# A change to a kernel

A Trainium2 kernel in raw Bass. Each change is traced through the code before it is run; then its result is given, and at the end why.

## The inputs

The reference program's inputs, by name, type and shape:

~~~text
L0_attn_x: float32 [1, 2048, 128]
L0_attn_Wqkv: float32 [128, 384]
L0_attn_bqkv: float32 [384]
L0_attn_Wout: float32 [128, 128]
L0_attn_bout: float32 [128]
L0_ffn_fast_b: float32 [16, 16]
L0_ffn_w_fc: float32 [512, 128]
L0_ffn_w_proj: float32 [128, 512]
L0_ffn_u: float32 [512, 16]
L0_ffn_v: float32 [16, 128]
L0_ffn_gate: float32 []
L1_attn_Wq: float32 [128, 128]
L1_attn_Wk: float32 [128, 128]
L1_attn_Wv: float32 [128, 128]
L1_attn_Wo: float32 [128, 128]
L1_ffn_wq: float32 [128, 128]
L1_ffn_wk: float32 [128, 128]
L1_ffn_wv: float32 [128, 128]
L1_ffn_wo: float32 [128, 128]
L1_ffn_w_router: float32 [128, 8]
L1_ffn_wg: float32 [8, 128, 384]
L1_ffn_wu: float32 [8, 128, 384]
L1_ffn_wd: float32 [8, 384, 128]
L1_ffn_g1: float32 [128]
L1_ffn_g2: float32 [128]
~~~

## The kernel

This version passes the check below. Parts that the changes do not touch are left out, as marked.

~~~python
from contextlib import ExitStack
import numpy as np
import concourse.bass as bass
from concourse import mybir
P = 128
S = 2048
T = S // P
H, D = 16, 8
HQ = 4
NQ = H // HQ
CH = 512
NC = S // CH
TC = CH // P
E = 8
# ... lines 15 to 18 left out
STACK = 8 * D
KROWS = 96
Q_PARTS = (0, 1, 2, 0, 1, 2, 0, 1)
K_PARTS = (0, 0, 0, 1, 1, 1, 2, 2)
SM_SCALE = float(1.0 / np.sqrt(D))
# ... lines 24 to 51 left out
READ = 58
# ... lines 53 to 55 left out
    _, cq, _, i, kc = UNITS[u]
# ... lines 57 to 84 left out
def first_bank(u, alone):
# ... lines 86 to 88 left out
class Chain:
    def __init__(self, eng, sem):
        self.eng, self.sem, self.n = eng, sem, 0
    def then(self, ins):
        self.n += 1
        ins.then_inc(self.sem, 1)
        self.eng.wait_ge(self.sem, self.n)
class Core:
    def __init__(self, nc, ctx):
        self.nc, self.ctx = nc, ctx
    def sb(self, name, shape, dt=F32):
        return self.ctx.enter_context(self.nc.sbuf_tensor(name, shape, dt))
    def sem(self, name):
        return self.ctx.enter_context(self.nc.semaphore(name))
    def dram(self, name, shape, dt):
        return self.nc.dram_tensor(name, shape, dt, kind="Internal").ap()
def fresh(eng, value, most):
    if value is None or isinstance(value, int):
        return value
    with eng.register() as reg:
        eng.reg_mov(reg, value)
        return eng.snap(reg, min_val=0, max_val=most)
# ... lines 111 to 116 stand in the diff
        @block.sync
        def _(sp):
            for dst, src in pairs[0::2]:
                sp.dma_start(dst, src).then_inc(landed, 16)
            sp.wait_ge(landed, 16 * len(pairs))
        @block.scalar
        def _(act):
            for dst, src in pairs[1::2]:
                act.dma_start(dst, src).then_inc(landed, 16)
def begin(nc, core, ps, c, x, others, weights, wo, wo_rows, w_fc, w_proj, fbT, v, uT, gate, fcT, projT):
    ident = c["ident"]
    G = F0 // P
    sums = core.sb("f0_sums", [P, G + 1])
    scale = core.sb("f0_scale", [P, G + 1])
# ... lines 131 to 134 left out
    w_landed, landed, wo_zeroed = core.sem("w_landed"), core.sem("landed"), core.sem("wo_zeroed")
    made, chain, tern_made, small = core.sem("const_made"), core.sem("f0_chain"), core.sem("f0_made"), core.sem("f0_small")
    turned, m1_moved, lowrank = core.sem("f0_turned"), core.sem("f0_m1_moved"), core.sem("f0_lowrank")
# ... lines 138 to 142 left out
        def _(sp):
            for dst, src in weights[0::2]:
                sp.dma_start(dst, src).then_inc(w_landed, 16)
            for dst, src in others[0::2]:
                sp.dma_start(dst, src).then_inc(landed, 16)
            sp.wait_ge(wo_zeroed, 1)
            for dst, src in wo_rows:
                sp.dma_start(dst, src).then_inc(landed, 16)
            sp.wait_ge(landed, 16 * (len(others) + len(wo_rows)))
            sp.wait_ge(w_landed, 16 * len(weights))
        @block.scalar
        def _(act):
            for dst, src in weights[1::2]:
                act.dma_start(dst, src).then_inc(w_landed, 16)
            for dst, src in others[1::2]:
                act.dma_start(dst, src).then_inc(landed, 16)
# ... lines 159 to 205 left out
        def _(pe):
            pe.wait_ge(w_landed, 16 * len(weights))
            pe.matmul(ps[0:RANK, 2, 0:P], fbT[:], v[:], start=True, stop=True).then_inc(small, 1)
            pe.wait_ge(made, 2)
            for y in range(2):
                pe.wait_ge(tern_made, y + 1)
                for g in range(G):
                    ins = pe.transpose(ps[:, y, g * P:(g + 1) * P], tern[:, y, g, :], ident[:])
                ins.then_inc(turned, 1)
            pe.wait_ge(m1_moved, 1)
            pe.matmul(ps[:, 3, :], m1[:], uT[:], start=True, stop=True).then_inc(lowrank, 1)
def norm_transpose(nc, core, ps, ident, tag, src, tok, cols, rms_gain=None, eps=1e-5):
    st = core.sb(f"{tag}_st", [P, T, 6])
    mv = core.sb(f"{tag}_mv", [P, T, 2])
    var = core.sb(f"{tag}_var", [P, T])
    root = core.sb(f"{tag}_root", [P, T])
    rstd = core.sb(f"{tag}_rstd", [P, T])
    chain = core.sem(f"{tag}_chain")
    var_ready, root_ready = core.sem(f"{tag}_var"), core.sem(f"{tag}_root")
    tok_ready, transposed, moved = core.sem(f"{tag}_tok"), core.sem(f"{tag}_tr"), core.sem(f"{tag}_moved")
    with nc.Block() as block:
# ... lines 227 to 251 left out
        def _(act):
            act.wait_ge(var_ready, 1)
            act.activation(root[:], var[:], ACT.Sqrt).then_inc(root_ready, 1)
            for n in range(NC):
                act.wait_ge(transposed, n + 1)
                act.copy(cols[:, n * CH:(n + 1) * CH], ps[:, n, :]).then_inc(moved, 1)
        @block.tensor
        def _(pe):
            for t in range(T):
                pe.wait_ge(tok_ready, t + 1)
                ins = pe.transpose(ps[:, t // TC, (t % TC) * P:(t % TC + 1) * P], tok[:, t, :], ident[:])
                if t % TC == TC - 1:
                    ins.then_inc(transposed, 1)
def split_parts(dve, ch, src, parts, rest):
    ch.then(dve.tensor_copy(parts[:, 0, :], src))
    ch.then(dve.tensor_tensor(rest, src, parts[:, 0, :], ALU.subtract))
    ch.then(dve.tensor_copy(parts[:, 1, :], rest))
    ch.then(dve.tensor_tensor(rest, rest, parts[:, 1, :], ALU.subtract))
    return dve.tensor_copy(parts[:, 2, :], rest)
def project_values(pe, ps, cols, wv, ready):
    for n in range(NC):
        for i in range(TC):
# ... lines 274 to 280 stand in the diff
    parts = core.sb("p0_parts", [P, 2, 3, S], BF16)
    biask = core.sb("p0_biask", [P, 1])
    relu = core.sb("ffn0_relu", [P, 2, G, CH])
    mm, moved, chain, v_ready, v_moved, kb, split, stored = (
        core.sem(f"p0_{n}") for n in ("mm", "moved", "chain", "v_ready", "v_moved", "kb", "split", "stored"))
    up, relued, squared, down, added, biased = (
        core.sem(f"ffn0_{n}") for n in ("up", "relued", "squared", "down", "added", "biased"))
    with nc.Block() as block:
        @block.tensor
        def _(pe):
            for x in range(2):
                for n in range(NC):
                    if x:
                        pe.wait_ge(moved, n + 1)
                    pe.matmul(ps[:, n, :], wqkv[:, x * P:(x + 1) * P], cols[:, n * CH:(n + 1) * CH],
                              start=True, stop=True).then_inc(mm, 1)
            project_values(pe, ps, cols, wqkv[:, 2 * P:3 * P], v_ready)
            for n in range(NC + 1):
# ... lines 299 to 306 left out
                if n:
# ... lines 308 to 313 left out
                    for i in range(TC):
                        for g in range(G):
                            ins = pe.matmul(ps[:, 4 + m % 2, i * P:(i + 1) * P], relu[:, m % 2, g, i * P:(i + 1) * P],
# ... lines 317 to 319 left out
        def _(act):
            act.wait_ge(kb, 1)
            for x in range(2):
                for n in range(NC):
                    act.wait_ge(mm, x * NC + n + 1)
                    act.activation(flat[:, x, n * CH:(n + 1) * CH], ps[:, n, :], ACT.Identity,
                                   bias=(biask[:] if x else bias[:, 0:1]),
                                   scale=(SM_SCALE if x else 1.0)).then_inc(moved, 1)
            for n in range(NC):
                if n >= 2:
                    act.wait_ge(down, n - 1)
                for g in range(G):
                    act.wait_ge(up, n * G + g + 1)
                    act.activation(relu[:, n % 2, g, :], ps[:, g, :], ACT.Relu).then_inc(relued, 1)
        @block.vector
        def _(dve):
# ... lines 336 to 339 left out
            dve.wait_ge(moved, NC)
            split_parts(dve, ch, flat[:, 0, :], parts[:, 0], rest[:]).then_inc(split, 1)
            for n in range(NC):
                dve.wait_ge(v_ready, n + 1)
                dve.tensor_tensor(values[:, n * TC:(n + 1) * TC, :],
                                  ps[:, 4 + n, :].rearrange("p (a b) -> p a b", a=TC),
                                  bias_v[:].rearrange("p (o b) -> p o b", o=1).to_broadcast([P, TC, P]), ALU.add
                                  ).then_inc(v_moved, 1)
            dve.wait_ge(biased, 1)
            for n in range(NC + 1):
                if n < NC:
                    dve.wait_ge(relued, (n + 1) * G)
                    dve.tensor_tensor(relu[:, n % 2], relu[:, n % 2], relu[:, n % 2], ALU.mult).then_inc(squared, 1)
                if n == 1:
                    dve.wait_ge(moved, 2 * NC)
                    split_parts(dve, ch, flat[:, 1, :], parts[:, 1], rest[:]).then_inc(split, 1)
                if n:
                    m = n - 1
                    sl = slice(m * TC, (m + 1) * TC)
                    dve.wait_ge(down, n)
                    dve.tensor_tensor(acc[:, sl, :], ps[:, 4 + m % 2, :].rearrange("p (a b) -> p a b", a=TC),
# ... lines 361 to 425 stand in the diff
    RC = HQ * TC
    part_max = core.sb(f"{tag}_pmax", [P, NC, RC, NC])
    neg_max = core.sb(f"{tag}_nmax", [P, NC, RC])
    max_parts = core.sb(f"{tag}_mparts", [P, NC, 2, RC], BF16)
    max_rows = core.sb(f"{tag}_mrows", [2 * RC, NC, P], BF16)
    dens = core.sb(f"{tag}_dens", [P, HQ * S // P])
    rdens = core.sb(f"{tag}_rdens", [P, HQ * S // P])
    rrows = core.sb(f"{tag}_rrows", [P, S])
    nothing = core.sb(f"{tag}_nothing", [P, 8])
    qs2 = qs[:].rearrange("p a h t -> p (a h t)")
    ks2 = ks[:].rearrange("p a h t -> p (a h t)")
    ctx2 = ctxu[:].rearrange("p a t -> p (a t)")
    QB = HQ * S
    max_dram, den_dram, rden_dram = scratch
    prepared, ticks, ticks_pool = core.sem(f"{tag}_prepared"), core.sem(f"{tag}_ticks"), core.sem(f"{tag}_ticks_pool")
    with nc.Block() as block:
        @block.vector
        def _(dve):
            dve.memset(part_max[:], FLOOR)
            dve.memset(ctxu[:, 0, :], 1.0)
# ... lines 446 to 452 stand in the diff
    neg_ready = core.sem(f"{tag}_neg_ready")
    chain = core.sem(f"{tag}_chain")
    rows_ready = core.sem(f"{tag}_rows_ready")
# ... lines 456 to 461 left out
    ctx_moved = core.sem(f"{tag}_ctx_moved")
# ... lines 463 to 465 left out
    last_scaled, projected = core.sem(f"{tag}_last_scaled"), core.sem(f"{tag}_projected")
    B0, O0 = 3, 7
    with nc.Block() as block:
# ... lines 469 to 482 stand in the diff
                             max_rows[:, cq, :]).then_inc(max_stored, 16)
                sp.wait_ge(max_stored, j * 16 * NC + 16 * (NC + cq + 1))
                sp.dma_start(qs[STACK:STACK + 2, bass.ds(buf, 1), :, cq * CH:(cq + 1) * CH],
                             max_dram[bass.ds(j, 1), cq].rearrange("o (a g i) q -> a o g (i q)", a=2, g=HQ)
                             ).then_inc(max_loaded[cq % 2], 16)
            def normalise(j):
                sp.wait_ge(ctx_moved, j * NC + 1)
                sp.dma_start(den_dram[bass.ds(j, 1)].rearrange("o g t -> (o g) t"),
                             ctx2[D:P:32, bass.ds(j * S, S)]).then_inc(den_out, 16)
# ... lines 492 to 499 left out
                for g in range(HQ):
                    sp.dma_start(rrows[32 * g:32 * g + 32, :],
                                 rden_dram[bass.ds(j, 1), g, :].to_broadcast([32, S])).then_inc(rden_in, 16)
            def body(j, ahead):
                maxima(j, j % 2, 1)
                if ahead:
                    sp.wait_ge(pv_done, j * NG + RING)
                    stage(j + 1, (j + 1) % 2)
                normalise(j)
                maxima(j, j % 2, 2)
# ... lines 510 to 516 stand in the diff
            body(NQ - 1, False)
            normalise(NQ)
        @block.tensor
        def _(pe):
            def first_unit(j, buf, u, alone):
# ... lines 522 to 538 left out
                ins = pe.matmul(ps[:, bank, 0:w], qs2[0:KROWS, bass.ds(buf * QB + g * S + cq * CH + i * P, P)],
                                ks2[0:KROWS, bass.ds(buf * QB + g * S + kc * CH, w)], start=True, stop=not diagonal)
                if diagonal:
                    ins = pe.matmul(ps[:, bank, w - P:w], c["identb"][:], c["future"][:], start=False, stop=True)
# ... lines 543 to 593 left out
            def project(q, n):
                for i in range(TC):
                    t = n * TC + i
                    ins = pe.matmul(ps[:, n, i * P:(i + 1) * P], ctxu[:, 1 + q, t * P:(t + 1) * P], wo[:, q, :],
                                    start=(q == 0 and i == 0), stop=(q == NQ - 1), skip_group_check=True)
                return ins
# ... lines 600 to 613 left out
        def _(act):
            def body(j):
                for k, (cq, t) in enumerate(GROUPS):
                    skip = max(0, t - TC * cq) * P
                    act.wait_ge(pv_done, j * NG + k + 1)
                    for g in range(HQ):
                        act.wait_ge(b_scored, j * HQ * NG + HQ * k + g + 1)
                        act.activation(probs[:, k % RING, g, skip:CH], ps[:, B0 + g, skip:CH],
                                       ACT.Exp).then_inc(exped, 1)
            with act.Fori(0, NQ) as j:
                body(j)
# ... lines 625 to 645 left out
        def _(dve):
# ... lines 647 to 693 left out
            dve.memset(nothing[:, 3:4], 0.0).then_inc(exped, HQ)
            dve.memset(nothing[:, 4:5], 0.0).then_inc(pv_done, RING)
            dve.memset(nothing[:, 5:6], 0.0).then_inc(ctx_moved, 1)
# ... lines 697 to 706 left out
            for n in range(NC):
                x = slice(n * CH, (n + 1) * CH)
                dve.tensor_tensor(ctxu[:, NQ, x], ctxu[:, NQ, x], rrows[:, x], ALU.mult).then_inc(last_scaled, 1)
            for n in range(NC):
                sl = slice(n * TC, (n + 1) * TC)
# ... lines 712 to 779 stand in the diff
                                             ("logits", "left", "pick", "first", "second", "ex"))
    best = core.sb("rt_best", [P, T])
    rank = core.sb("rt_rank", [P, T])
    best2 = core.sb("rt_best2", [P, T])
    tot = core.sb("rt_tot", [P, T])
    scored, chain, shifted, exped = core.sem("rt_scored"), core.sem("rt_chain"), core.sem("rt_shifted"), core.sem("rt_exped")
    def wide(x):
        return x[:].rearrange("p (t o) -> p t o", o=1).to_broadcast(shape)
    with nc.Block() as block:
        @block.tensor
        def _(pe):
            for t in range(T):
                ins = pe.matmul(ps[:, 0, t * E:(t + 1) * E], cols[:, t * P:(t + 1) * P], w_router[:], start=True, stop=True)
            ins.then_inc(scored, 1)
# ... lines 794 to 816 left out
        def _(act):
            act.wait_ge(shifted, 1)
            act.activation(ex[:], ex[:], ACT.Exp).then_inc(exped, 1)
def experts(nc, core, ps, ident, cols, wg, wu, wd, combine, rows_dram, acc, out):
    W = 2 * HID + HC * P
    UE = NC * HC
    G = 3
# ... lines 824 to 832 left out
    nothing = core.sb("moe_nothing", [P, 8])
# ... lines 834 to 836 left out
     down, weigh, added, back, summed, stored, c_split, final) = (core.sem(f"moe_{n}") for n in names)
# ... lines 838 to 841 left out
        pe.matmul(bank, high, x_high, start=first, stop=False)
        pe.matmul(bank, high, x_low, start=False, stop=False)
        return pe.matmul(bank, low, x_high, start=False, stop=last)
    with nc.Block() as block:
# ... lines 846 to 934 left out
        def _(pool):
            with pool.Fori(0, E // 2) as pair:
                e = pair * 2
                for u in range(2 * UE):
                    h_part = (slice(None), (u // HC) % 2, u % HC)
                    pool.wait_ge(high_made, e * UE + u + 1)
                    pool.tensor_tensor(h_low[h_part], hidden[:, u % G, :], h_high[h_part].bitcast(F32),
                                       ALU.subtract).then_inc(low_made, 1)
        @block.vector
        def _(dve):
# ... lines 945 to 968 left out
            with dve.Fori(0, E // 2) as pair:
                e = pair * 2
                for half in range(2):
                    for n in range(NC):
# ... lines 973 to 980 left out
                        if n == 1:
                            dve.wait_ge(placed[1 - half], pair * 48 + 48 * (half + 1))
                            split_weights(e + half + 2, 1 - half)
                            dve.wait_ge(spread_in[1 - half], pair * 16 + 16 * (half + 1))
                add(e, 2 * NC - 1)
            for n in range(NC):
                t = slice(n * TC, (n + 1) * TC)
                dve.wait_ge(back, n + 1)
                dve.tensor_tensor(acc[:, t, :], ps[:, n, :].rearrange("p (a b) -> p a b", a=TC), acc[:, t, :],
                                  ALU.add).then_inc(final, 1)
def build(nc, a, out):
    with ExitStack() as outer:
        core = Core(nc, outer)
        ps = outer.enter_context(nc.psum_tensor("psum", [P, 8, CH], F32))
        c = {"ident": core.sb("ident", [P, P]), "identb": core.sb("identb", [P, P], BF16),
             "future": core.sb("future", [P, P], BF16)}
        ident = c["ident"]
        x = core.sb("x", [P, T, P])
        xn = core.sb("xn", [P, T, P])
        cols = core.sb("cols", [P, S])
        values = core.sb("values", [P, T, P])
        hid = core.sb("hid", [P, T, P])
# ... lines 1003 to 1008 stand in the diff
        rows_dram = core.dram("combine_rows", (E, S), F32)
        def tokens(ap):
            return ap.rearrange("(t p) d -> p t d", p=P)
# ... lines 1012 to 1024 stand in the diff
            bout = w0.sb("bout", [P, P])
            with ExitStack() as early:
                e0 = Core(nc, early)
                wqkv, bias, bias_v = e0.sb("wqkv", [P, 3 * P]), e0.sb("bias", [P, 2]), e0.sb("bias_v", [P, P])
                w_fc, w_proj = e0.sb("w_fc", [P, F0 // P, P]), e0.sb("w_proj", [P, F0])
                fbT, v, uT, gate = e0.sb("fbT", [RANK, RANK]), e0.sb("v", [RANK, P]), e0.sb("uT", [RANK, F0]), e0.sb("gate", [P, 1])
                fcT, projT = e0.sb("fcT", [P, F0]), e0.sb("projT", [P, F0 // P, P])
                weights = [(w_fc[:], a["w_fc"].rearrange("(g p) d -> p g d", p=P)), (w_proj[:], a["w_proj"]),
                           (fbT[:], a["fast_bT"]), (v[:], a["v"]), (uT[:], a["uT"]),
                           (gate[:], a["gate"].partition_broadcast(P))]
                others = [(x[:], tokens(a["x"])), (wqkv[:], a["Wqkv"]), (bias[:], a["bqk"]),
                          (bias_v[:], a["bv"].partition_broadcast(P)), (bout[:], a["bout"].partition_broadcast(P))]
# ... lines 1037 to 1075 stand in the diff
            w_router, g2 = w2.sb("w_router", [P, E]), w2.sb("g2", [P, P])
            order, combine = w2.sb("order", [P, T, E]), w2.sb("combine", [P, T, E])
            s = w2.sem("hid_added")
            load(nc, w2, "l3", [
                (w_router[:], a["w_router"]),
                (g2[:], a["g2"].partition_broadcast(P)), (order[:], a["order"].partition_broadcast(P))])
            norm_transpose(nc, w2, ps, ident, "n3", hid, xn, cols, rms_gain=g2, eps=1e-6)
            with nc.Block() as block:
                @block.vector
                def _(dve):
                    dve.tensor_tensor(x[:], x[:], hid[:], ALU.add).then_inc(s, 1)
            route(nc, w2, ps, cols, w_router, order, combine)
            experts(nc, w2, ps, ident, cols, a["wg"], a["wu"], a["wd"], combine, rows_dram, x, out)
def shape_tables():
    t = np.arange(S, dtype=np.float32)
    f = (1.0 / 10000.0 ** (np.arange(0, D, 2, dtype=np.float32) / D)).astype(np.float32)
    ang = np.einsum("i,j->ij", t, f)
    cos, sin = np.cos(ang).T, np.sin(ang).T
    head = np.arange(P) % D
    sign_pairs = np.where(head % 2, 1.0, -1.0)[:, None].astype(np.float32)
# ... lines 1096 to 1101 stand in the diff
    import concourse.bacc as _bacc
    from concourse.bass_utils import run_bass_kernel_spmd as _run
    i = {k: np.asarray(v) for k, v in inputs.items()}
    head = np.arange(P)
    pairs = head ^ 1
    halves = head ^ (D // 2)
# ... lines 1108 to 1129 left out
~~~

## The check

Each version is built for the chip and then run in the instruction-level simulator with its race detector on. The run must end, and the outputs must be finite and agree with the reference within bounds. A version can fail by a data race, a semaphore race, a deadlock, NaN or inf, wrong values, a read of memory that it has not written, or a refusal by the build. The simulator fills memory that was never written with NaN and refuses most reads of bytes that still belong to an earlier tile.

## Change 1, to the kernel above

~~~diff
--- before.py
+++ after.py
@@ -111,6 +111,22 @@
 def wait_apart(eng, sem, value, ticks):
     eng.wait_ge(sem, value)
     eng.sem_inc(ticks, 1)
+def stage_parts(sp, stack, which, x, parts_dram, j, buf, staged):
+    columns = bass.ds(buf * HQ * S, HQ * S)
+    for r, part in enumerate(which):
+        sp.dma_start(stack[r * D:(r + 1) * D, columns].rearrange("d (h t) -> d h t", h=HQ),
+                     parts_dram[x, part, bass.ds(j * HQ * D, HQ * D), :].rearrange("(h d) t -> d h t", h=HQ)
+                     ).then_inc(staged, 16)
+def clear_maxima(sp, stack, buf, staged):
+    columns = bass.ds(buf * HQ * S, HQ * S)
+    sp.dma_start(stack[STACK:STACK + 2, columns], stack[STACK + 2:STACK + 4, columns]).then_inc(staged, 16)
+def store_and_stage_first(sp, c, parts, parts_dram, split, each, stored, staged):
+    for x, (name, which) in enumerate((("qs", Q_PARTS), ("ks", K_PARTS))):
+        sp.wait_ge(split, each * (x + 1))
+        sp.dma_start(parts_dram[x].rearrange("a p t -> p a t"), parts[:, x]).then_inc(stored, 16)
+        sp.wait_ge(stored, 16 * (x + 1))
+        stage_parts(sp, c[name][:].rearrange("p a h t -> p (a h t)"), which, x, parts_dram, 0, 0, staged)
+    clear_maxima(sp, c["qs"][:].rearrange("p a h t -> p (a h t)"), 0, staged)
 def load(nc, core, tag, pairs):
     landed = core.sem(f"{tag}_landed")
     with nc.Block() as block:
@@ -274,7 +290,7 @@
             t = n * TC + i
             ins = pe.matmul(ps[:, 4 + n, i * P:(i + 1) * P], cols[:, t * P:(t + 1) * P], wv, start=True, stop=True)
         ins.then_inc(ready, 1)
-def qkv_and_ffn(nc, core, ps, cols, wqkv, bias, bias_v, values, parts_dram, fcT, projT, bout, acc):
+def qkv_and_ffn(nc, core, ps, c, cols, wqkv, bias, bias_v, values, parts_dram, fcT, projT, bout, acc, staged):
     G = F0 // P
     flat = core.sb("p0_qk", [P, 2, S])
     rest = core.sb("p0_rest", [P, S])
@@ -361,65 +377,8 @@
                                       acc[:, sl, :], ALU.add).then_inc(added, 1)
         @block.sync
         def _(sp):
-            for x in range(2):
-                sp.wait_ge(split, x + 1)
-                sp.dma_start(parts_dram[x].rearrange("a p t -> p a t"), parts[:, x]).then_inc(stored, 16)
-            sp.wait_ge(stored, 32)
-def qkv_rope(nc, core, ps, tag, cols, wq, wqr, wk, wkr, wv, cos, sin, values, finish, k_scale, parts_dram=None,
-             out=None):
-    flat = out if out is not None else core.sb(f"{tag}_qk", [P, 2, S])
-    turn = core.sb(f"{tag}_turn", [P, S])
-    mm, used, chain = core.sem(f"{tag}_mm"), core.sem(f"{tag}_used"), core.sem(f"{tag}_chain")
-    vmm, split, stored = core.sem(f"{tag}_vmm"), core.sem(f"{tag}_split"), core.sem(f"{tag}_stored")
-    vmoved = core.sem(f"{tag}_vmoved")
-    parts = core.sb(f"{tag}_parts", [P, 2, 3, S], BF16) if parts_dram is not None else None
-    with nc.Block() as block:
-        @block.tensor
-        def _(pe):
-            for x, (w, wr) in enumerate(((wq, wqr), (wk, wkr))):
-                for n in range(NC):
-                    u = x * NC + n
-                    if u >= 2:
-                        pe.wait_ge(used, 2 * (u - 1))
-                    for y, ww in enumerate((w, wr)):
-                        ins = pe.matmul(ps[:, 2 * (u % 2) + y, :], ww, cols[:, n * CH:(n + 1) * CH],
-                                        start=True, stop=True)
-                    ins.then_inc(mm, 1)
-            project_values(pe, ps, cols, wv, vmm)
-        @block.vector
-        def _(dve):
-            ch = Chain(dve, chain)
-            for x in range(2):
-                s = k_scale if x else 1.0
-                for n in range(NC):
-                    u = x * NC + n
-                    sl = slice(n * CH, (n + 1) * CH)
-                    dve.wait_ge(mm, u + 1)
-                    dve.scalar_tensor_tensor(out=flat[:, x, sl], in0=ps[:, 2 * (u % 2), :], scalar=s,
-                                             in1=cos[:, sl], op0=ALU.mult, op1=ALU.mult).then_inc(used, 1)
-                    dve.scalar_tensor_tensor(out=turn[:, sl], in0=ps[:, 2 * (u % 2) + 1, :], scalar=s,
-                                             in1=sin[:, sl], op0=ALU.mult, op1=ALU.mult).then_inc(used, 1)
-                dve.wait_ge(used, 2 * NC * (x + 1))
-                ch.then(dve.tensor_tensor(flat[:, x, :], flat[:, x, :], turn[:], ALU.add))
-                if finish == "relu":
-                    ch.then(dve.tensor_scalar(flat[:, x, :], flat[:, x, :], 0.0, None, ALU.max))
-                else:
-                    split_parts(dve, ch, flat[:, x, :], parts[:, x], turn[:]).then_inc(split, 1)
-                    dve.wait_ge(split, x + 1)
-        @block.scalar
-        def _(act):
-            for n in range(NC):
-                act.wait_ge(vmm, n + 1)
-                act.copy(values[:, n * TC:(n + 1) * TC, :],
-                         ps[:, 4 + n, :].rearrange("p (a b) -> p a b", a=TC)).then_inc(vmoved, 1)
-        if parts_dram is not None:
-            @block.sync
-            def _(sp):
-                for x in range(2):
-                    sp.wait_ge(split, x + 1)
-                    sp.dma_start(parts_dram[x].rearrange("a p t -> p a t"), parts[:, x]).then_inc(stored, 16)
-                sp.wait_ge(stored, 32)
-def attention(nc, core, ps, tag, parts_dram, values, c, ctxu, scratch, wo, base, out):
+            store_and_stage_first(sp, c, parts, parts_dram, split, 1, stored, staged)
+def attention(nc, core, ps, tag, parts_dram, values, c, ctxu, scratch, wo, base, out, staged):
     qs, ks = c["qs"], c["ks"]
     probs = core.sb(f"{tag}_probs", [P, RING, HQ, CH])
     vq = core.sb(f"{tag}_vq", [P, T, HQ, 32])
@@ -446,7 +405,6 @@
             dve.memset(vq[:], 0.0).then_inc(prepared, 1)
             dve.wait_ge(prepared, 1)
             dve.memset(vq[:, :, :, D:D + 1], 1.0)
-    staged = core.sem(f"{tag}_staged")
     v_placed = core.sem(f"{tag}_v_placed")
     a_scored = core.sem(f"{tag}_a_scored")
     a_free = core.sem(f"{tag}_a_free")
@@ -469,14 +427,9 @@
         @block.sync
         def _(sp):
             def stage(j, buf):
-                for x, (stack, which) in enumerate(((qs2, Q_PARTS), (ks2, K_PARTS))):
-                    for r, part in enumerate(which):
-                        sp.dma_start(
-                            stack[r * D:(r + 1) * D, bass.ds(buf * QB, QB)].rearrange("d (h t) -> d h t", h=HQ),
-                            parts_dram[x, part, bass.ds(j * HQ * D, HQ * D), :].rearrange("(h d) t -> d h t", h=HQ)
-                        ).then_inc(staged, 16)
-                sp.dma_start(qs2[STACK:STACK + 2, bass.ds(buf * QB, QB)],
-                             qs2[STACK + 2:STACK + 4, bass.ds(buf * QB, QB)]).then_inc(staged, 16)
+                stage_parts(sp, qs2, Q_PARTS, 0, parts_dram, j, buf, staged)
+                stage_parts(sp, ks2, K_PARTS, 1, parts_dram, j, buf, staged)
+                clear_maxima(sp, qs2, buf, staged)
             def maxima(j, buf, cq):
                 sp.wait_ge(rows_ready, j * NC + cq + 1)
                 sp.dma_start(max_dram[bass.ds(j, 1), cq].rearrange("o r q -> (o r) q"),
@@ -510,7 +463,6 @@
                 maxima(j, j % 2, 3)
                 if ahead:
                     maxima(j + 1, (j + 1) % 2, 0)
-            stage(0, 0)
             maxima(0, 0, 0)
             with sp.Fori(0, NQ - 1) as j:
                 body(j, True)
@@ -712,68 +664,264 @@
                 dve.wait_ge(projected, n + 1)
                 dve.tensor_tensor(out[:, sl, :], ps[:, n, :].rearrange("p (a b) -> p a b", a=TC), base[:, sl, :],
                                   ALU.add).then_inc(chain, 1)
-def linear_attention(nc, core, ps, ident, qk, values, wo, blocks, acc):
-    ktok = core.sb("la_ktok", [P, T, P])
-    ones = core.sb("la_ones", [P, 1])
-    vk = core.sb("la_vk", [P, P])
-    kden = core.sb("la_kden", [P, P])
-    ksum = core.sb("la_ksum", [P, 1])
-    den = core.sb("la_den", [P, S])
-    rden = core.sb("la_rden", [P, S])
-    att = core.sb("la_att", [P, S])
-    names = ("turned", "moved", "summed", "chain", "weights", "applied", "normed", "projected", "ones", "added")
-    turned, moved, summed, chain, weights, applied, normed, projected, ones_made, added = (core.sem(f"la_{n}") for n in names)
+def layer1_front(nc, core, ps, c, sooner, later, second_tables, wo_heads, wo_rows, wl, wf, tables, by_token, g1, blocks, heads,
+                 x, xn, hid, cols, values, parts_dram, staged):
+    ident = c["ident"]
+    st, mv = core.sb("n1_st", [P, T, 6]), core.sb("n1_mv", [P, 2, T, 2])
+    var, root, rstd = core.sb("n1_var", [P, 2, T]), core.sb("n1_root", [P, 2, T]), core.sb("n1_rstd", [P, 2, T])
+    q_lin = core.sb("q_lin", [P, S])
+    k_lin = core.sb("k_lin", [P, T, P])
+    v_lin = core.sb("v_lin", [P, T, P + 1])
+    TURNS, RESTS = 3, 4
+    flat, turn = core.sb("flat", [P, TURNS, CH]), core.sb("turn", [P, TURNS, CH])
+    rest = core.sb("rest", [P, RESTS, CH])
+    parts = core.sb("parts1", [P, 2, 3, S], BF16)
+    ksum, kv = core.sb("ksum", [P, 1]), core.sb("kv", [P, P + H])
+    den = core.sb("den", [P, T, H])
+    names = ("sooner", "later", "tables", "wo_zeroed", "ones", "chain", "var", "root", "tok", "transposed", "moved",
+             "projected", "rotated", "added", "relued", "kv_projected", "v_lin_moved", "v_projected", "v_moved",
+             "part0", "part1", "part2", "rested", "rested2", "stored",
+             "summed", "kv_made", "applied", "normed", "turned", "ctx_moved", "out_projected", "out_added")
+    (sooner_in, later_in, tables_in, wo_zeroed, ones_made, chain, var_ready, root_ready, tok_ready, transposed, moved,
+     projected, rotated, added, relued, kv_projected, v_lin_moved, v_projected, v_moved,
+     part0, part1, part2, rested, rested2, stored,
+     summed, kv_made, applied, normed, turned, ctx_moved, out_projected, out_added) = (core.sem(f"f1_{n}") for n in names)
+    SOONER, LATER, TABLES = 16 * len(sooner), 16 * (len(later) + len(wo_rows)), 16 * len(second_tables)
+    NU2 = 2 * NC
+    halves = ps[:].rearrange("p b (a w) -> p (b a) w", a=2)
+    def chunk(n):
+        return slice(n * CH, (n + 1) * CH)
+    def tiles(n):
+        return slice(n * TC, (n + 1) * TC)
+    def pair(u):
+        return 4 + 2 * (u % 2)
+    def quad(n):
+        return 4 * (n % 2)
     with nc.Block() as block:
+        @block.sync
+        def _(sp):
+            for dst, src in sooner:
+                sp.dma_start(dst, src).then_inc(sooner_in, 16)
+            for dst, src in later:
+                sp.dma_start(dst, src).then_inc(later_in, 16)
+            sp.wait_ge(wo_zeroed, 1)
+            for dst, src in wo_rows:
+                sp.dma_start(dst, src).then_inc(later_in, 16)
+            sp.wait_ge(rotated, 2 * NC)
+            for dst, src in second_tables:
+                sp.dma_start(dst, src).then_inc(tables_in, 16)
+            store_and_stage_first(sp, c, parts, parts_dram, part2, NC, stored, staged)
+            sp.wait_ge(later_in, LATER)
+            sp.wait_ge(tables_in, TABLES)
         @block.tensor
         def _(pe):
-            for t in range(T):
-                ins = pe.transpose(ps[:, t // TC, (t % TC) * P:(t % TC + 1) * P], qk[:, 1, t * P:(t + 1) * P], ident[:])
-                if t % TC == TC - 1:
-                    ins.then_inc(turned, 1)
-            pe.wait_ge(ones_made, 1)
-            pe.wait_ge(moved, NC)
-            for t in range(T):
-                pe.matmul(ps[:, 4, 0:P], ktok[:, t, :], values[:, t, :], start=(t == 0), stop=(t == T - 1))
-            for t in range(T):
-                ins = pe.matmul(ps[:, 5, 0:1], ktok[:, t, :], ones[:], start=(t == 0), stop=(t == T - 1))
-            ins.then_inc(summed, 1)
-            pe.wait_ge(weights, 1)
-            for n in range(NC):
-                if n >= 1:
-                    pe.wait_ge(normed, n)
-                pe.matmul(ps[:, 6, :], kden[:], qk[:, 0, n * CH:(n + 1) * CH], start=True, stop=True)
-                pe.matmul(ps[:, 7, :], vk[:], qk[:, 0, n * CH:(n + 1) * CH], start=True, stop=True).then_inc(applied, 1)
-            for n in range(NC):
-                pe.wait_ge(normed, n + 1)
+            def transposes(y, tok, first_bank):
+                for t in range(T):
+                    pe.wait_ge(tok_ready, y * T + t + 1)
+                    ins = pe.transpose(ps[:, first_bank + t // TC, (t % TC) * P:(t % TC + 1) * P], tok[:, t, :], ident[:])
+                    if t % TC == TC - 1:
+                        ins.then_inc(transposed, 1)
+            def project(u, w, wt, x):
+                for y, ww in enumerate((w, wt)):
+                    ins = pe.matmul(ps[:, pair(u) + y, :], ww, cols[:, x], start=True, stop=True)
+                ins.then_inc(projected, 1)
+            transposes(0, xn, 0)
+            pe.wait_ge(sooner_in, SOONER)
+            for n in range(NC):
+                pe.wait_ge(moved, n + 1)
+                if n >= 2:
+                    pe.wait_ge(rotated, 2 * (n - 1))
+                project(n, wl[:, 0, :], wl[:, 1, :], chunk(n))
+            for n in range(NC):
+                if n == 1:
+                    pe.wait_ge(rotated, 2 * NC)
+                if n >= 2:
+                    pe.wait_ge(rotated, 2 * (NC + n - 1))
+                    pe.wait_ge(v_lin_moved, n - 1)
                 for i in range(TC):
                     t = n * TC + i
-                    ins = pe.matmul(ps[:, n, i * P:(i + 1) * P], att[:, t * P:(t + 1) * P], wo[:], start=True, stop=True)
-                ins.then_inc(projected, 1)
+                    ins = pe.matmul(ps[:, quad(n) + i, 0:3 * P], cols[:, t * P:(t + 1) * P],
+                                    wl[:, 2:5, :].rearrange("p a b -> p (a b)"), start=True, stop=True)
+                ins.then_inc(kv_projected, 1)
+            pe.wait_ge(rotated, 2 * (2 * NC - 1))
+            pe.wait_ge(v_lin_moved, NC - 1)
+            transposes(1, hid, 0)
+            pe.wait_ge(later_in, LATER)
+            pe.wait_ge(v_lin_moved, NC)
+            for u in range(NU2):
+                if u < NC:
+                    pe.wait_ge(moved, NC + u + 1)
+                pe.wait_ge(rotated, 2 * (2 * NC + max(0, u - 1)))
+                y = 2 * (u // NC)
+                project(u, wf[:, y, :], wf[:, y + 1, :], chunk(u % NC))
+            for n in range(NC):
+                for t in range(n * TC, (n + 1) * TC):
+                    ins = pe.matmul(ps[:, n, (t % TC) * P:(t % TC + 1) * P], cols[:, t * P:(t + 1) * P], wf[:, 4, :],
+                                    start=True, stop=True)
+                ins.then_inc(v_projected, 1)
+            pe.wait_ge(relued, 2 * NC)
+            pe.wait_ge(ones_made, 1)
+            pe.wait_ge(rotated, 2 * (2 * NC + NU2))
+            for t in range(T):
+                ins = pe.matmul(ps[:, 4, 0:P + 1], k_lin[:, t, :], v_lin[:, t, :], start=(t == 0), stop=(t == T - 1))
+            ins.then_inc(summed, 1)
+            pe.wait_ge(v_moved, NC)
+            pe.wait_ge(kv_made, 1)
+            for t in range(T):
+                ins = pe.matmul(halves[:, t, 0:P + H], q_lin[:, t * P:(t + 1) * P], kv[:], start=True, stop=True)
+                if t % TC == TC - 1:
+                    ins.then_inc(applied, 1)
+            for n in range(NC + 1):
+                if n < NC:
+                    pe.wait_ge(normed, n + 1)
+                    for i in range(TC):
+                        ins = pe.transpose(ps[:, 2 * n, i * P:(i + 1) * P], k_lin[:, n * TC + i, :], ident[:])
+                    ins.then_inc(turned, 1)
+                if n:
+                    pe.wait_ge(ctx_moved, n)
+                    for i in range(TC):
+                        t = (n - 1) * TC + i
+                        ins = pe.matmul(ps[:, 2 * n - 1, i * P:(i + 1) * P], cols[:, t * P:(t + 1) * P], wl[:, 5, :],
+                                        start=True, stop=True)
+                    ins.then_inc(out_projected, 1)
         @block.scalar
         def _(act):
+            def columns(y):
+                for n in range(NC):
+                    act.wait_ge(transposed, y * NC + n + 1)
+                    act.copy(cols[:, chunk(n)], ps[:, n, :]).then_inc(moved, 1)
+            act.wait_ge(var_ready, 1)
+            act.activation(root[:, 0], var[:, 0], ACT.Sqrt).then_inc(root_ready, 1)
+            columns(0)
+            for n in range(NC):
+                act.wait_ge(added, n + 1)
+                act.activation(q_lin[:, chunk(n)], q_lin[:, chunk(n)], ACT.Relu).then_inc(relued, 1)
+            act.wait_ge(var_ready, 2)
+            act.activation(root[:, 1], var[:, 1], ACT.Sqrt).then_inc(root_ready, 1)
+            for n in range(NC):
+                act.wait_ge(kv_projected, n + 1)
+                act.copy(v_lin[:, tiles(n), 0:P], ps[:, quad(n):quad(n) + TC, 2 * P:3 * P]).then_inc(v_lin_moved, 1)
+                act.wait_ge(added, NC + n + 1)
+                act.activation(k_lin[:, tiles(n), :], k_lin[:, tiles(n), :], ACT.Relu).then_inc(relued, 1)
+            columns(1)
+            for u in range(NU2 + 2):
+                if u < NU2:
+                    act.wait_ge(added, 2 * NC + u + 1)
+                    act.copy(parts[:, u // NC, 0, chunk(u % NC)], flat[:, u % TURNS, :]).then_inc(part0, 1)
+                if 1 <= u <= NU2:
+                    act.wait_ge(rested, u)
+                    act.copy(parts[:, (u - 1) // NC, 1, chunk((u - 1) % NC)], rest[:, (u - 1) % RESTS, :]).then_inc(part1, 1)
+                if u >= 2:
+                    act.wait_ge(rested2, u - 1)
+                    act.copy(parts[:, (u - 2) // NC, 2, chunk((u - 2) % NC)], rest[:, (u - 2) % RESTS, :]).then_inc(part2, 1)
+            for n in range(NC):
+                act.wait_ge(v_projected, n + 1)
+                act.copy(values[:, tiles(n), :], ps[:, n, :].rearrange("p (a b) -> p a b", a=TC)).then_inc(v_moved, 1)
             for n in range(NC):
                 act.wait_ge(turned, n + 1)
-                act.copy(ktok[:, n * TC:(n + 1) * TC, :],
-                         ps[:, n, :].rearrange("p (a b) -> p a b", a=TC)).then_inc(moved, 1)
+                act.copy(cols[:, chunk(n)], ps[:, 2 * n, :]).then_inc(ctx_moved, 1)
+        @block.gpsimd
+        def _(pool):
+            pool.memset(wo_heads[:], 0.0).then_inc(wo_zeroed, 1)
+            pool.memset(v_lin[:, :, P:P + 1], 1.0).then_inc(ones_made, 1)
+            def add_turned(m, out):
+                pool.wait_ge(rotated, 2 * (m + 1))
+                pool.tensor_tensor(out, out, turn[:, m % TURNS, :], ALU.add).then_inc(added, 1)
+            for n in range(NC):
+                add_turned(n, q_lin[:, chunk(n)])
+            for n in range(NC):
+                add_turned(NC + n, k_lin[:, tiles(n), :].rearrange("p a b -> p (a b)"))
+            for u in range(NU2 + 2):
+                if u < NU2:
+                    add_turned(2 * NC + u, flat[:, u % TURNS, :])
+                if u >= 2:
+                    v = u - 2
+                    pool.wait_ge(part1, v + 1)
+                    pool.tensor_tensor(rest[:, v % RESTS, :], rest[:, v % RESTS, :], parts[:, v // NC, 1, chunk(v % NC)],
+                                       ALU.subtract).then_inc(rested2, 1)
         @block.vector
         def _(dve):
             ch = Chain(dve, chain)
-            dve.memset(ones[:], 1.0).then_inc(ones_made, 1)
+            def statistics(y, src):
+                for t in range(T):
+                    last = dve.bn_stats(st[:, t, :], src[:, t, :])
+                ch.then(last)
+                for t in range(T):
+                    last = dve.bn_aggr(mv[:, y, t, :], st[:, t, :])
+                ch.then(last)
+            def rotate(m, out, plain, turned_form, cos, sin, scale):
+                if m >= TURNS:
+                    dve.wait_ge(added, m - TURNS + 1)
+                t = turn[:, m % TURNS, :]
+                if len(out.shape) == 4:
+                    t = t.rearrange("p (a h d) -> p a h d", a=TC, h=H)
+                for dst, src, table in ((out, plain, cos), (t, turned_form, sin)):
+                    if scale is None:
+                        dve.tensor_tensor(dst, src, table, ALU.mult).then_inc(rotated, 1)
+                    else:
+                        dve.scalar_tensor_tensor(out=dst, in0=src, scalar=scale, in1=table, op0=ALU.mult, op1=ALU.mult
+                                                 ).then_inc(rotated, 1)
+            statistics(0, x)
+            dve.tensor_scalar(var[:, 0], mv[:, 0, :, 1], 1e-5, None, ALU.add).then_inc(var_ready, 1)
+            dve.wait_ge(root_ready, 1)
+            ch.then(dve.reciprocal(rstd[:, 0], root[:, 0]))
+            for t in range(T):
+                dve.tensor_scalar(xn[:, t, :], x[:, t, :], mv[:, 0, t, 0:1], rstd[:, 0, t:t + 1],
+                                  ALU.subtract, ALU.mult).then_inc(tok_ready, 1)
+            dve.wait_ge(sooner_in, SOONER)
+            for n in range(NC):
+                dve.wait_ge(projected, n + 1)
+                rotate(n, q_lin[:, chunk(n)], ps[:, pair(n), :], ps[:, pair(n) + 1, :],
+                       tables[:, 0, chunk(n)], tables[:, 1, chunk(n)], None)
+            dve.wait_ge(tok_ready, T)
+            statistics(1, xn)
+            ch.then(dve.tensor_tensor(var[:, 1], mv[:, 1, :, 0], mv[:, 1, :, 0], ALU.mult))
+            dve.scalar_tensor_tensor(out=var[:, 1], in0=mv[:, 1, :, 1], scalar=1e-6, in1=var[:, 1],
+                                     op0=ALU.add, op1=ALU.add).then_inc(var_ready, 1)
+            dve.wait_ge(root_ready, 2)
+            ch.then(dve.reciprocal(rstd[:, 1], root[:, 1]))
+            for t in range(T):
+                dve.scalar_tensor_tensor(out=hid[:, t, :], in0=xn[:, t, :], scalar=rstd[:, 1, t:t + 1],
+                                         in1=g1[:], op0=ALU.mult, op1=ALU.mult).then_inc(tok_ready, 1)
+            for n in range(NC):
+                dve.wait_ge(v_lin_moved, n + 1)
+                four = slice(quad(n), quad(n) + TC)
+                plain, turned_form = (ps[:, four, y * P:(y + 1) * P].rearrange("p a (h d) -> p a h d", h=H) for y in range(2))
+                cos, sin = (by_token[:, y, tiles(n)].rearrange("p a (o d) -> p a o d", o=1).to_broadcast([P, TC, H, D])
+                            for y in range(2))
+                rotate(NC + n, k_lin[:, tiles(n), :].rearrange("p a (h d) -> p a h d", h=H), plain, turned_form, cos, sin, None)
+            dve.wait_ge(tables_in, TABLES)
+            for u in range(NU2 + 1):
+                if u < NU2:
+                    dve.wait_ge(projected, NC + u + 1)
+                    if u >= TURNS:
+                        dve.wait_ge(rested, u - TURNS + 1)
+                    rotate(2 * NC + u, flat[:, u % TURNS, :], ps[:, pair(u), :], ps[:, pair(u) + 1, :],
+                           tables[:, 0, chunk(u % NC)], tables[:, 1, chunk(u % NC)], SM_SCALE if u >= NC else None)
+                if u:
+                    v = u - 1
+                    dve.wait_ge(part0, v + 1)
+                    if v >= RESTS:
+                        dve.wait_ge(part2, v - RESTS + 1)
+                    dve.tensor_tensor(rest[:, v % RESTS, :], flat[:, v % TURNS, :], parts[:, v // NC, 0, chunk(v % NC)],
+                                      ALU.subtract).then_inc(rested, 1)
             dve.wait_ge(summed, 1)
-            ch.then(dve.tensor_copy(ksum[:], ps[:, 5, 0:1]))
-            ch.then(dve.tensor_tensor(vk[:], ps[:, 4, 0:P], blocks[:], ALU.mult))
-            dve.tensor_scalar(kden[:], blocks[:], ksum[:, 0:1], None, ALU.mult).then_inc(weights, 1)
-            for n in range(NC):
-                sl = slice(n * CH, (n + 1) * CH)
+            dve.wait_ge(later_in, LATER)
+            ch.then(dve.tensor_copy(ksum[:], ps[:, 4, P:P + 1]))
+            ch.then(dve.tensor_tensor(kv[:, 0:P], ps[:, 4, 0:P], blocks[:], ALU.mult))
+            dve.tensor_scalar(kv[:, P:], heads[:], ksum[:, 0:1], None, ALU.mult).then_inc(kv_made, 1)
+            for n in range(NC):
                 dve.wait_ge(applied, n + 1)
-                ch.then(dve.tensor_scalar(den[:, sl], ps[:, 6, :], 1e-6, None, ALU.add))
-                ch.then(dve.reciprocal(rden[:, sl], den[:, sl]))
-                dve.tensor_tensor(att[:, sl], ps[:, 7, :], rden[:, sl], ALU.mult).then_inc(normed, 1)
-            for n in range(NC):
-                sl = slice(n * TC, (n + 1) * TC)
-                dve.wait_ge(projected, n + 1)
-                dve.tensor_tensor(acc[:, sl, :], ps[:, n, :].rearrange("p (a b) -> p a b", a=TC), acc[:, sl, :],
-                                  ALU.add).then_inc(added, 1)
+                ch.then(dve.tensor_scalar(den[:, tiles(n)], halves[:, tiles(n), P:P + H], 1e-6, None, ALU.add))
+                ch.then(dve.reciprocal(den[:, tiles(n)], den[:, tiles(n)]))
+                dve.tensor_tensor(k_lin[:, tiles(n), :].rearrange("p a (h d) -> p a h d", h=H),
+                                  halves[:, tiles(n), 0:P].rearrange("p a (h d) -> p a h d", h=H),
+                                  den[:, tiles(n)].rearrange("p a (h o) -> p a h o", o=1).to_broadcast([P, TC, H, D]),
+                                  ALU.mult).then_inc(normed, 1)
+            for n in range(NC):
+                dve.wait_ge(out_projected, n + 1)
+                dve.tensor_tensor(x[:, tiles(n), :], ps[:, 2 * n + 1, :].rearrange("p (a b) -> p a b", a=TC),
+                                  x[:, tiles(n), :], ALU.add).then_inc(out_added, 1)
 def route(nc, core, ps, cols, w_router, order, combine):
     shape = [P, T, E]
     logits, left, pick, first, second, ex = (core.sb(f"rt_{n}", shape) for n in
@@ -1003,6 +1151,7 @@
         attending = outer.enter_context(ExitStack())
         stacks = Core(nc, attending)
         c["qs"], c["ks"] = stacks.sb("qs", [P, 2, HQ, S], BF16), stacks.sb("ks", [P, 2, HQ, S], BF16)
+        staged0, staged1 = core.sem("staged0"), core.sem("staged1")
         parts_dram = core.dram("parts", (2, 3, P, S), BF16)
         scratch = [[core.dram(f"maxima{n}", (NQ, NC, 2 * HQ * TC, P), BF16), core.dram(f"sums{n}", (NQ + 1, HQ, S), F32),
                     core.dram(f"rsums{n}", (NQ + 1, HQ, S), F32)] for n in range(2)]
@@ -1012,13 +1161,6 @@
         def quad_rows(wo, dst):
             return [(dst[32 * g:32 * g + D, :, :], wo.rearrange("(q g d) n -> g d q n", q=NQ, g=HQ)[g])
                     for g in range(HQ)]
-        def zero(tag, tensors):
-            z = core.sem(f"{tag}_zero")
-            with nc.Block() as block:
-                @block.vector
-                def _(dve):
-                    for t in tensors:
-                        dve.memset(t[:], 0.0).then_inc(z, 1)
         with ExitStack() as ctx0:
             w0 = Core(nc, ctx0)
             wo = w0.sb("wo0", [P, NQ, P])
@@ -1037,39 +1179,34 @@
                 begin(nc, e0, ps, c, x, others, weights, wo, quad_rows(a["Wout"], wo),
                       w_fc, w_proj, fbT, v, uT, gate, fcT, projT)
                 norm_transpose(nc, e0, ps, ident, "n0", x, xn, cols)
-                qkv_and_ffn(nc, e0, ps, cols, wqkv, bias, bias_v, values, parts_dram, fcT, projT, bout, x)
+                qkv_and_ffn(nc, e0, ps, c, cols, wqkv, bias, bias_v, values, parts_dram, fcT, projT, bout, x, staged0)
             ctxu = w0.sb("ctx0", [P, NQ + 1, S])
             with ExitStack() as att:
-                attention(nc, Core(nc, att), ps, "a0", parts_dram, values, c, ctxu, scratch[0], wo, x, x)
+                attention(nc, Core(nc, att), ps, "a0", parts_dram, values, c, ctxu, scratch[0], wo, x, x, staged0)
         with ExitStack() as ctx1:
             w1 = Core(nc, ctx1)
             wo = w1.sb("wo1", [P, NQ, P])
-            zero("z1", [wo])
             with ExitStack() as early:
                 e1 = Core(nc, early)
-                wl = e1.sb("wl", [P, 6, P])
-                wf = e1.sb("wf", [P, 5, P])
-                g1 = e1.sb("g1", [P, P])
-                cos, sin = e1.sb("cos", [P, S]), e1.sb("sin", [P, S])
-                blocks = e1.sb("blocks", [P, P])
-                load(nc, w1, "l1", [
+                wl, wf = e1.sb("wl", [P, 6, P]), e1.sb("wf", [P, 5, P])
+                g1, blocks, heads = e1.sb("g1", [P, P]), e1.sb("blocks", [P, P]), e1.sb("heads", [P, H])
+                tables = e1.sb("tables", [P, 2, S])
+                by_token = e1.sb("by_token", [P, 2, T, D])
+                sooner = [
                     *[(wl[:, i, :], a[n]) for i, n in enumerate(("Wq", "Wq_turned", "Wk", "Wk_turned", "Wv", "Wo"))],
+                    (tables[:, 0, :], a["cos_pairs"]), (tables[:, 1, :], a["sin_pairs"]),
+                    (by_token[:, 0], a["cos_tokens"].rearrange("(t p) d -> p t d", p=P)),
+                    (by_token[:, 1], a["sin_tokens"].rearrange("(t p) d -> p t d", p=P)),
+                    (g1[:], a["g1"].partition_broadcast(P))]
+                later = [
                     *[(wf[:, i, :], a[n]) for i, n in enumerate(("wq", "wq_turned", "wk", "wk_turned", "wv"))],
-                    (g1[:], a["g1"].partition_broadcast(P)), (blocks[:], a["blocks"]),
-                    (cos[:], a["cos_pairs"]), (sin[:], a["sin_pairs"]), *quad_rows(a["wo"], wo)])
-                norm_transpose(nc, e1, ps, ident, "n1", x, xn, cols)
-                with ExitStack() as lin:
-                    l1 = Core(nc, lin)
-                    qk = l1.sb("la_qk", [P, 2, S])
-                    qkv_rope(nc, l1, ps, "pl", cols, *(wl[:, i, :] for i in range(5)), cos, sin, values, "relu", 1.0, out=qk)
-                    linear_attention(nc, l1, ps, ident, qk, values, wl[:, 5, :], blocks, x)
-                load(nc, w1, "l2", [(cos[:], a["cos_halves"]), (sin[:], a["sin_halves"])])
-                norm_transpose(nc, e1, ps, ident, "n2", xn, hid, cols, rms_gain=g1, eps=1e-6)
-                qkv_rope(nc, e1, ps, "pf", cols, *(wf[:, i, :] for i in range(5)), cos, sin, values, "split", SM_SCALE,
-                         parts_dram=parts_dram)
+                    (blocks[:], a["blocks"]), (heads[:], a["heads"])]
+                second_tables = [(tables[:, 0, :], a["cos_halves"]), (tables[:, 1, :], a["sin_halves"])]
+                layer1_front(nc, e1, ps, c, sooner, later, second_tables, wo, quad_rows(a["wo"], wo), wl, wf, tables, by_token,
+                             g1, blocks, heads, x, xn, hid, cols, values, parts_dram, staged1)
             ctxu = w1.sb("ctx1", [P, NQ + 1, S])
             with ExitStack() as att:
-                attention(nc, Core(nc, att), ps, "a1", parts_dram, values, c, ctxu, scratch[1], wo, xn, hid)
+                attention(nc, Core(nc, att), ps, "a1", parts_dram, values, c, ctxu, scratch[1], wo, xn, hid, staged1)
         attending.close()
         with ExitStack() as ctx2:
             w2 = Core(nc, ctx2)
@@ -1096,6 +1233,9 @@
     sign_halves = np.where(head >= D // 2, 1.0, -1.0)[:, None].astype(np.float32)
     return {"cos_pairs": cos[head // 2], "sin_pairs": sin[head // 2] * sign_pairs,
             "cos_halves": cos[head % (D // 2)], "sin_halves": sin[head % (D // 2)] * sign_halves,
+            "cos_tokens": cos.T[:, np.arange(D) // 2],
+            "sin_tokens": sin.T[:, np.arange(D) // 2] * np.where(np.arange(D) % 2, 1.0, -1.0).astype(np.float32),
+            "heads": (np.arange(P)[:, None] // D == np.arange(H)[None]).astype(np.float32),
             "blocks": (np.arange(P)[:, None] // D == np.arange(P)[None] // D).astype(np.float32),
             "order": np.tile(E - np.arange(E, dtype=np.float32), (T, 1))}
 def kernel(**inputs):
~~~

### Trace

1. Hunks in order.
- New helpers `stage_parts`, `clear_maxima`, `store_and_stage_first`: DMAs into `qs`/`ks` buffer 0, semaphores `split`, `stored`, `staged`.
- `qkv_and_ffn` takes `c` and `staged`; its sync engine calls `store_and_stage_first`; `qkv_rope` goes.
- `attention` takes `staged` from outside; `stage(0, 0)` goes.
- `linear_attention` becomes `layer1_front`: one block, five engines, all eight PSUM banks, rings `flat`/`turn` (3) and `rest` (4), a `tables` reload.
- `build`: `staged0`, `staged1`; `zero`, two `load`s and two `norm_transpose`s go; `tables`, `by_token`, `heads` come.
- `shape_tables`: `cos_tokens`, `sin_tokens`, `heads`.

2. Staging. For x=0: wait `split>=1`, store, wait `stored>=16`; for x=1 `stored>=32` with the first store finished. One store is in flight at a time. The count on `staged` is 8+8+1 DMAs, as in `stage(0, 0)`. `clear_maxima` reads `qs` rows 66:68; their writer and the waits on `staged` are left out. The removed `sp.wait_ge(stored, 32)` survives inside the helper. `parts` is fully stored before the block ends; the staging targets live in `attending`.

3. SBUF per partition during `layer1_front`, in bytes. `qs`+`ks` 65536; `x`, `xn`, `cols`, `values`, `hid` 40960; `ident`, `identb`, `future` 1024; `wo1` 2048; `wl` 3072, `wf` 2560, `g1` 512, `blocks` 512, `heads` 64, `tables` 16384, `by_token` 1024; statistics about 1024; `q_lin` 8192, `k_lin` 8192, `v_lin` 8256; `flat`+`turn` 12288; `rest` 8192; `parts1` 24576; `kv` 576, `den` 1024. About 206000 bytes, 201 KiB, against about 208 KiB usable in the Trainium skill, SBUF — State Buffer. It fits by some 7 KiB.

4. Linear q (m=0..3). PE n=2 waits `rotated>=2`, both reads of banks 4,5 by m=0; n=3 waits 4. `rotate` m=3 waits `added>=1` before reusing `turn` slot 0. `rotated` comes from DVE only, `added` from Pool only.

5. Linear k, v. n=0 writes banks 0-3; ACT's copies of them are covered by `moved>=4`. n=1 writes banks 4-7 after `rotated>=8`. n=2 waits `rotated>=10` (m=4) and `v_lin_moved>=1`; n=3 waits 12 and 2. Can ACT and DVE read one bank together? `dve.wait_ge(v_lin_moved, n + 1)` puts DVE after ACT's copy, which itself waited on `kv_projected`. Output width 384 fits a bank. A cycle? ACT waits `added>=5` after its copy; Pool m=4 needs `rotated>=10`; DVE m=4 needs `v_lin_moved>=1` and `added>=2`; DVE earlier needs `root_ready>=2`, which ACT gives before this loop. All are reachable.

6. `transposes(1, hid, 0)` follows `rotated>=14` (m=6, banks 0-3) and `v_lin_moved>=3`. `columns(1)` overwrites `cols` after `transposed>=5`; the transposes follow the k/v matmuls that read `cols`, and matmuls start and complete in program order by the Trainium skill, PSUM — Partial Sum Buffer. Statistics: `st` is rewritten after the chained `bn_aggr`; `xn` is read after `tok_ready>=16`.

7. Full q, k (u=0..7, m=8..15). u=0,1 wait `rotated>=16` and `v_lin_moved>=4`; u=2 waits 18 (m=8, banks 4,5); u=7 waits 28 (m=13, u=5). The reload of `tables` waits `rotated>=8`, the last readers of the first tables; DVE reads after `tables_in>=32`. `flat` slot reuse at u=3 waits `rested>=1`, whose subtract waited `part0>=1`. `rest` reuse at v=4 waits `part2>=1`, which followed `rested2>=1`. Interleaving: DVE u=0, Pool add, ACT part0, DVE u=1 then `rested` 1, ACT needs `added>=10` then `rested>=1`; Pool u=2 needs `rotated>=22` before `part1>=1`; ACT u=2 needs `added>=11`, then `rested>=2`, `rested2>=1`. DVE u=2 needs only `added>=8`. The pattern advances to `part2=8`. The stores wait `part2>=4` and 8; `part1` and `part0` precede these through the chain.

8. Values and `kv`. Value matmuls into banks 0-3 follow `moved>=8` (u=3). The sum into bank 4 waits `rotated>=32`, `relued>=8`, `ones_made`. `halves[:, t, 0:144]` is bank t//2, half t%2; each matmul is a closed group, so clearing bits loses no data. They wait `v_moved>=4` and `kv_made`, which follows the chained reads of bank 4. `kv[:, 0:P]` is chained before the `kv_made` instruction.

9. Output stage. Chunk n of `halves` occupies banks 2n, 2n+1; DVE reads them after `applied>=n+1` while PE writes higher banks. Transposes into bank 2n wait `normed>=n+1`; the projection into bank 2n-1 follows `normed>=n` already waited. ACT reads bank 2n-2 before `ctx_moved>=n`. DVE's final add reads bank 2n+1 after `out_projected`; PE then writes 2n+2 and ACT reads it, different banks. `k_lin` rewrite follows `summed`. `cols` rewrite follows `turned`, after the value matmuls.

10. Neighbours on one engine without a wait. `var[:, 1]`: square chained, then the add. Pool `add_turned` writes `q_lin` after DVE's write by `rotated`. Pool's in-place `rest` subtract follows `part1`, which followed `rested`. The Pool memset of `v_lin` column 128 and ACT's columns 0:128 are disjoint. Does the final `x` write follow DVE's earlier reads? It lies behind `tok_ready`, PE and `out_projected`. `mv[:, 1]` is separate from `mv[:, 0]`.

11. Shared semaphores. `later_in` is waited at its full 16*(7+4)=176, `sooner_in` at 176. `relued`, `moved`, `projected`, `tok_ready` each have one engine. `wo_rows` follow `wo_zeroed`. The number of semaphores grows by about 33 here while two norms, two ropes and `linear_attention` (about 40) go; the total shrinks.

12. Operands. Pool touches SBUF only. DVE instructions have one PSUM input each. The k rotation has shape [P,4,16,8], three free dims, through `tensor_tensor` (`scale` None); `scalar_tensor_tensor` stays two-dimensional. `t` is rearranged to match. `by_token` DMA runs are 32 contiguous bytes. Whether `kernel` passes the new tables on is in lines left out.

13. Values. `cos_tokens[t, d]=cos[d//2, t]` matches `cos[head // 2]`, with sign + on odd d as in `sign_pairs`. Old numerator: att[e]=Σ_d vk[d,e]q[d]; new: q_lin.T @ kv[:, 0:P], the same. Old denominator Σ_d blocks[d,e]ksum[d]q[d]; new per head by `heads`. Bank 4 column 128 is k.T@1. RMS: mean²+var+1e-6. The split into three parts repeats `split_parts`, with the bf16 copies now on ACT; the remainder absorbs any rounding difference. `SM_SCALE` applies at u>=4, the k half with `wf[:, 2:4]`. The base for attention stays `xn`, unmodified.

14. Weighing. No printed line gives an unordered access, cycle or overflow. The riskiest new access is the transpose into bank 2n over live `halves` data, closed by `pe.wait_ge(normed, n + 1)`; next is the k/v bank reuse, closed by `rotated` and `v_lin_moved`. Remaining risk lies in staging DMAs outstanding across a block end and the tight SBUF. The version is expected to pass.

Verdict before the run: it passes the check (chance of passing: 66 in 100).

### Result

The version passed the check.

## Why change 1 passed

A near version failed with a data race:

~~~text
PsumBankConflict: PSUM bank conflict (core 0): DVE READ(psum) and the earlier Activation READ(psum) both use PSUM bank 0, partitions 0-31, and nothing orders them: the earlier instruction is Activation instruction #685 and engine DVE is only synchronized with Activation instructions through #684.
Prior Instruction I-9106 : ACT TensorCopy wait:S[f1_kv_projected]>=1 out=[dt.float32@v_lin_set:[[2064, 128], [129, 4], [1, 128]]] in=[dt.float32@psum_set+256:[[4096, 128], [512, 4], [1, 128]]]  update:S[f1_v_lin_moved]++1
[cut]
~~~

From that version to this one:

~~~diff
--- before.py
+++ after.py
@@ -678,5 +678,5 @@
     parts = core.sb("parts1", [P, 2, 3, S], BF16)
     ksum, kv = core.sb("ksum", [P, 1]), core.sb("kv", [P, P + H])
-    den = core.sb("den", [P, TC, H])
+    den = core.sb("den", [P, T, H])
     names = ("sooner", "later", "tables", "wo_zeroed", "ones", "chain", "var", "root", "tok", "transposed", "moved",
              "projected", "rotated", "added", "relued", "kv_projected", "v_lin_moved", "v_projected", "v_moved",
@@ -885,5 +885,5 @@
                                          in1=g1[:], op0=ALU.mult, op1=ALU.mult).then_inc(tok_ready, 1)
             for n in range(NC):
-                dve.wait_ge(kv_projected, n + 1)
+                dve.wait_ge(v_lin_moved, n + 1)
                 four = slice(quad(n), quad(n) + TC)
                 plain, turned_form = (ps[:, four, y * P:(y + 1) * P].rearrange("p a (h d) -> p a h d", h=H) for y in range(2))
@@ -895,4 +895,6 @@
                 if u < NU2:
                     dve.wait_ge(projected, NC + u + 1)
+                    if u >= TURNS:
+                        dve.wait_ge(rested, u - TURNS + 1)
                     rotate(2 * NC + u, flat[:, u % TURNS, :], ps[:, pair(u), :], ps[:, pair(u) + 1, :],
                            tables[:, 0, chunk(u % NC)], tables[:, 1, chunk(u % NC)], SM_SCALE if u >= NC else None)
@@ -911,9 +913,9 @@
             for n in range(NC):
                 dve.wait_ge(applied, n + 1)
-                ch.then(dve.tensor_scalar(den[:], halves[:, tiles(n), P:P + H], 1e-6, None, ALU.add))
-                ch.then(dve.reciprocal(den[:], den[:]))
+                ch.then(dve.tensor_scalar(den[:, tiles(n)], halves[:, tiles(n), P:P + H], 1e-6, None, ALU.add))
+                ch.then(dve.reciprocal(den[:, tiles(n)], den[:, tiles(n)]))
                 dve.tensor_tensor(k_lin[:, tiles(n), :].rearrange("p a (h d) -> p a h d", h=H),
                                   halves[:, tiles(n), 0:P].rearrange("p a (h d) -> p a h d", h=H),
-                                  den[:].rearrange("p a (h o) -> p a h o", o=1).to_broadcast([P, TC, H, D]),
+                                  den[:, tiles(n)].rearrange("p a (h o) -> p a h o", o=1).to_broadcast([P, TC, H, D]),
                                   ALU.mult).then_inc(normed, 1)
             for n in range(NC):
~~~

The easiest place to break is the merged k/v projection. One matmul writes `ps[:, quad(n) + i, 0:3 * P]`, so v (columns 256:384) and both forms of k (columns 0:256) share banks 0-3 or 4-7. ACT copies v out of them while DVE rotates k from them.

The deciding rule is in the Trainium skill, PSUM — Partial Sum Buffer: two engines on one bank and quadrant at once collide, reads against reads and disjoint columns included. The message agrees.

The line that keeps it right is `dve.wait_ge(v_lin_moved, n + 1)`. It puts DVE's reads after ACT's copy, which itself waited on `kv_projected`, so the matmuls are covered too.

The near version had `dve.wait_ge(kv_projected, n + 1)`, so both readers waited for PE and neither for the other. The message names I-9106, ACT's copy into `v_lin` from PSUM offset 256 over 4 banks, waiting on `f1_kv_projected>=1`: trip n=0, banks 0-3. It reports a DVE read of bank 0 synchronized with ACT only through #684, while the copy is #685. The DVE instruction is cut; it is likely the first `tensor_tensor` of `rotate` at m=4. By the skill page such an overlap gives wrong reads and status 1004 on a chip; not run. The simulator pass settles nothing about the chip.

The trace in hindsight. The forecast was right. Step 5 met the conflict in the message: it asked whether ACT and DVE read one bank together and closed it with `dve.wait_ge(v_lin_moved, n + 1)`, a line the near version lacked. Step 14 ranked that place second.

Step 11 is loose in "about 40) go; the total shrinks": two norms (6 each), two ropes (7 each) and `linear_attention` (10) make 36, or 39 with two loads and `zero`. The number created does shrink, but the old ones stood in nested scopes, at most 25 of them live together; the 33 new ones are all live together.

Step 7 is false in "DVE u=2 needs only `added>=8`": that trip also waits `projected>=7` and then `part0>=2`, both of which are reachable. Step 9 has an order wrong in "PE then writes 2n+2": PE writes bank 2n+2 before the projection that gives `out_projected`, and afterwards writes 2n+4 and 2n+3; these too differ from bank 2n+1, so its conclusion stands.

Steps 2 and 12 rested on left-out lines: the writer of `qs` rows 66:68, the waits on `staged`, the table hand-over in `kernel`. The pass settles the SBUF fit and the semaphore count, and, in the simulator, those and the staging DMAs across the block end.

To carry over. When a change packs outputs for two engines into one PSUM bank, check that the second reader is ordered after the first reader, here by a wait on its semaphore, and not only after the matmul: reads by ACT and DVE of disjoint columns of one bank and quadrant still conflict when nothing orders them.
